# A change to a kernel

A Trainium2 kernel in raw Bass. Each change is traced through the code before it is run; then its result is given, and at the end why.

## The inputs

From the reference program:

~~~python
kernel_name = 'mk_conv_attn_hybrid_d4_conv_nchw128_9806b4'
~~~

The reference program's inputs, by name, type and shape:

~~~text
x: float32 [4, 128, 64, 64]
L0_conv_w_value: float32 [128, 128]
L0_conv_b_value: float32 [128]
L0_conv_w_off: float32 [128, 256]
L0_conv_b_off: float32 [256]
L0_conv_w_out: float32 [128, 128]
L0_conv_b_out: float32 [128]
L0_conv_bn_gamma: float32 [128]
L0_conv_bn_beta: float32 [128]
L0_conv_bn_mean: float32 [128]
L0_conv_bn_var: float32 [128]
L1_conv_lin1_w: float32 [128, 128]
L1_conv_lin1_b: float32 [128]
L1_conv_dw_w: float32 [128, 1, 3, 3]
L1_conv_dw_b: float32 [128]
L1_conv_fc_in_w: float32 [128, 32]
L1_conv_mam_in_w: float32 [2, 32, 257]
L1_conv_mam_conv_w: float32 [2, 192, 4]
L1_conv_mam_conv_b: float32 [2, 192]
L1_conv_mam_dt_bias: float32 [2, 1]
L1_conv_mam_A_log: float32 [2, 1]
L1_conv_mam_D: float32 [2, 1]
L1_conv_mam_norm_w: float32 [2, 64]
L1_conv_mam_out_w: float32 [2, 64, 32]
L1_conv_fc_out_w: float32 [32, 128]
L1_conv_bn_g: float32 [128]
L1_conv_bn_b: float32 [128]
L1_conv_conv4_w: float32 [128, 128]
L1_conv_conv4_b: float32 [128]
L2_attn_theta_attn: float32 [8]
L2_attn_phi_ffn: float32 [8]
L2_attn_w1: float32 [2048, 8]
L2_attn_b1: float32 [2048]
L2_attn_w2: float32 [128, 2048]
L2_attn_b2: float32 [128]
L2_attn_gamma1: float32 [128]
L2_attn_beta1: float32 [128]
L2_attn_gamma2: float32 [128]
L2_attn_beta2: float32 [128]
L2_ffn_router_w: float32 [128, 8]
L2_ffn_router_b: float32 [8]
L2_ffn_expert_w: float32 [8, 128, 128]
L2_ffn_expert_b: float32 [8, 128]
L3_attn_W1: float32 [256, 16]
L3_attn_b1: float32 [16]
L3_attn_w2: float32 [16, 1]
L3_attn_b2: float32 [1]
L3_ffn_router_w: float32 [128, 8]
L3_ffn_router_b: float32 [8]
L3_ffn_expert_w: float32 [8, 128, 128]
L3_ffn_expert_b: float32 [8, 128]
~~~

## The kernel

This version passes the check below. Parts that the changes do not touch are left out, as marked.

~~~python
from contextlib import ExitStack, contextmanager
import numpy as np
import concourse.bass as bass
from concourse import mybir
F32 = mybir.dt.float32
BF16 = mybir.dt.bfloat16
I32 = mybir.dt.int32
ACT = mybir.ActivationFunctionType
ALU = mybir.AluOpType
AX = mybir.AxisListType
P = 128
NB, HH, WW = 4, 64, 64
L = HH * WW
NT = L // P
BANK = 512
NEG = -1.0e30
G, K, OM = 8, 9, 32
# ... lines 18 to 24 left out
    before = p[:, None] <= p[None, :]
# ... lines 26 to 47 left out
def stage_semaphores(nc, tag):
    used = []
    def sem(name):
        used.append(nc.alloc_semaphore(tag + name))
        nc.gpsimd.sem_inc(used[-1], 1)
        return used[-1]
    yield sem
    nc.clear_and_free_semaphores(used)
    nc.all_engine_barrier()
class Chain:
    def __init__(self, eng, sem, base=0):
        self.eng, self.sem, self.base, self.n = eng, sem, base, 0
# ... lines 60 to 89 left out
def deform_near(nc, d, X, C, far_flag):
    tag = "near_"
    with stage_semaphores(nc, tag) as sem, ExitStack() as ctx:
        def sb(name, shape, dt=F32):
            return ctx.enter_context(nc.sbuf_tensor(tag + name, shape, dt))
# ... lines 95 to 129 left out
        block = ctx.enter_context(nc.Block())
        NU = 4 * NB
        NCC = NCL * NCL
        SHIFTS = [(cls, dy, dx) for cls in range(NCC) for dy in shifts_of(cls // NCL) for dx in shifts_of(cls % NCL)]
# ... lines 134 to 136 left out
        NGR = len(SIZES)
        G_FIRST = [sum(SIZES[:g]) for g in range(NGR + 1)]
# ... lines 139 to 148 left out
        FIRST_PIECES = [(0, 0, 8), (0, 8, 16), (0, 16, 24)]
# ... lines 150 to 158 left out
        prep = [("b", 0), ("o", 0, 1), ("o", 0, 0)] + [("v",) + z for z in FIRST_PIECES] + [("o", 0, 2)]
# ... lines 160 to 167 left out
        def _(sp):
            for b in range(NB):
                sp.dma_start(X[:, b * L:(b + 1) * L], d["x"][b].rearrange("c h w -> c (h w)")).then_inc(x_loaded[b], 16)
                if b == 0:
                    row = d["L0_conv_b_value"].rearrange("(a c) -> a c", a=1)
                    sp.dma_start(WF, d["L0_conv_w_off"]).then_inc(w_loaded, 16)
                    sp.dma_start(BRAW, d["L0_conv_b_off"].rearrange("(a c) -> a c", a=1)).then_inc(w_loaded, 16)
                    sp.dma_start(WV2[:, 0:P], d["L0_conv_w_value"]).then_inc(w_loaded, 16)
                    sp.dma_start(WV2[:, P:192], d["L0_conv_w_value"][:, 0:64]).then_inc(w_loaded, 16)
                    sp.dma_start(BR[:, 0:P], row).then_inc(w_loaded, 16)
                    sp.dma_start(BR[:, P:192], row[:, 0:64]).then_inc(w_loaded, 16)
                    sp.dma_start(C["all"], d["consts"]).then_inc(w_loaded, 16)
                    sp.dma_start(DC_[:, :], d["deform_consts"]).then_inc(c_loaded, 16)
                    sp.dma_start(WO2[:, 0, :], d["L0_conv_w_out"]).then_inc(c_loaded, 16)
                    for h in range(2):
                        sp.dma_start(WO2[64 * h:64 * h + 64, 1, :], d["L0_conv_w_out"][64 - 64 * h:128 - 64 * h, :]).then_inc(c_loaded, 16)
                    for i, n in enumerate(("b_out", "bn_gamma", "bn_beta", "bn_mean", "bn_var")):
                        sp.dma_start(COL[:, i:i + 1], d["L0_conv_" + n].rearrange("(c a) -> c a", a=1)).then_inc(c_loaded, 16)
            for b in range(NB):
                sp.wait_ge(x_loaded[b], 1 + 16)
            sp.wait_ge(w_loaded, 1 + 7 * 16)
            sp.wait_ge(c_loaded, 1 + 9 * 16)
        @block.gpsimd
        def _(pool):
# ... lines 192 to 217 left out
        def _(v):
# ... lines 219 to 241 left out
            for kind in range(3):
                for h in range(2):
                    src = slice(kind, 2 * K, 2) if kind < 2 else slice(2 * K, 3 * K)
# ... lines 245 to 260 left out
            def product(U, t):
                S, u, g = U * NSH + t, U % 4, group_of(t)
                gi, first = U * NGR + g, t == G_FIRST[g]
                _, dy, dx = SHIFTS[t]
# ... lines 265 to 313 left out
        def _(a):
# ... lines 315 to 423 left out
        def _(t):
# ... lines 425 to 518 left out
def deform_wide(nc, d, X, consts):
# ... lines 520 to 522 left out
    UT = NT // 2
    UN = UT * P
    GK = G * K
    with stage_semaphores(nc, tag) as sem, ExitStack() as ctx:
        def sb(name, shape, dt=F32):
            return ctx.enter_context(nc.sbuf_tensor(tag + name, shape, dt))
# ... lines 529 to 539 left out
        W = sb("shift_weights", [P, UT * G])
# ... lines 541 to 559 left out
        C, at = dict(consts), 0
# ... lines 561 to 566 left out
        loaded, cleared, bn_ready = sem("loaded"), sem("cleared"), sem("bn_ready")
# ... lines 568 to 571 left out
        ax_ready, hx_ready, pp_ready, w_ready = sem("ax_ready"), sem("hx_ready"), sem("pp_ready"), sem("w_ready")
# ... lines 573 to 575 left out
        prep, sq_ready = sem("vector_prep"), sem("sq_ready")
        block = ctx.enter_context(nc.Block())
# ... lines 578 to 580 left out
        def _(sp):
            sp.dma_start(X[:, :].rearrange("p (b n) -> p b n", b=NB), d["x"].rearrange("b c h w -> c b (h w)")).then_inc(loaded, 16)
            sp.dma_start(WV[:, :], d["L0_conv_w_value"]).then_inc(loaded, 16)
            sp.dma_start(WO[:, :], d["L0_conv_w_out"]).then_inc(loaded, 16)
            sp.dma_start(WF[:, :], d["L0_conv_w_off"]).then_inc(loaded, 16)
            sp.dma_start(BOFF[:, :], d["L0_conv_b_off"].partition_broadcast(P)).then_inc(loaded, 16)
            for i, n in enumerate(cols):
                sp.dma_start(COL[:, i:i + 1], d["L0_conv_" + n].rearrange("(c a) -> c a", a=1)).then_inc(loaded, 16)
            sp.dma_start(CW[:, :], d["wide_consts"]).then_inc(loaded, 16)
            sp.wait_ge(loaded, 1 + 16 * n_loads)
        @block.gpsimd
        def _(pool):
            pool.memset(VP[:, 0:L], 0.0).then_inc(cleared, 1)
            pool.memset(VP[:, 2 * L:3 * L], 0.0).then_inc(cleared, 1)
            pool.memset(ZR[:, :], 0.0).then_inc(cleared, 1)
        @block.vector
        def _(v):
# ... lines 598 to 670 left out
        def _(a):
# ... lines 672 to 719 left out
        def _(t):
# ... lines 721 to 776 left out
NC = NT
NJ = L // BANK
QC = BANK // P
RPB = BANK // WW
# ... lines 781 to 800 left out
def mamba_layer(nc, d, X, C):
    tag = "l1_"
    with stage_semaphores(nc, tag) as sem, ExitStack() as ctx:
        def sb(name, shape, dt=F32):
            return ctx.enter_context(nc.sbuf_tensor(tag + name, shape, dt))
        WP, PAD, OR = WW + 2, DC - 1, HH // 2 + 2
# ... lines 807 to 830 left out
        ECH = sb("chunk_decay", [P, 2, NC])
        ST = sb("stats", [P, NB * NJ, 6])
        MV, SC, SH, GB = sb("bn_mean_var", [P, 2]), sb("bn_scale", [P, 1]), sb("bn_shift", [P, 1]), sb("gate_bias", [P, 1])
        ps = ctx.enter_context(nc.psum_tensor(tag + "sums", [P, 8, BANK], F32))
        CUM, YB, HB = 4, 6, 7
        (loaded, cleared, nea_exp, wprep) = (sem(n) for n in ("loaded", "cleared", "exp_A", "weights_ready"))
# ... lines 837 to 849 left out
        block = ctx.enter_context(nc.Block())
# ... lines 851 to 899 left out
        def _(sp):
            sp.dma_start(WALL[:, :], d["mamba"][:, 0:n_w]).then_inc(loaded, 16)
            sp.dma_start(TAPS, d["mamba"][:, n_w:n_w + MAMBA_TAPS]).then_inc(loaded, 16)
            sp.wait_ge(cleared, 1 + 4)
            for m in range(NBLK):
                b, j = block_in(m)
                sp.wait_ge(s_ready, 1 + (b + 1) * NJ)
                if m:
                    sp.wait_ge(z_done, 1 + m)
                for r in range(2):
                    for k in range(DC):
                        o = j * BANK + (k if r == 0 else 2 * PAD - k)
                        sp.dma_start(S4[DM * k:DM * k + DM, r, :], S2[DM * b:DM * b + DM, o:o + BANK]).then_inc(s4_loaded, 16)
            sp.wait_ge(s4_loaded, 1 + NBLK * 2 * DC * 16)
        @block.gpsimd
        def _(pool):
            pool.memset(O1[:, :], 0.0).then_inc(cleared, 1)
            pool.memset(S2[:, 0:PAD], 0.0).then_inc(cleared, 1)
            pool.memset(S2[:, PAD + L:], 0.0).then_inc(cleared, 1)
            pool.memset(ONES[:, :], 1.0).then_inc(cleared, 1)
            pool.memset(MEAN64[:, :], 0.0).then_inc(cleared, 1)
            pool.wait_ge(cleared, 1 + 5)
            for r in range(2):
                pool.memset(MEAN64[DI * r:DI * r + DI, DI * r:DI * r + DI], 1.0 / DI).then_inc(cleared, 1)
            pool.wait_ge(wprep, 1 + 1)
            for q in range(NBLK):
                b, j = block_out(q)
                pool.wait_ge(dt_ready, 1 + 2 * b + 2)
                if q:
                    pool.wait_ge(cum_done, 1 + q)
                for r in range(2):
                    pool.tensor_tensor(R[:, r, :, :], C["tri_" + "fb"[r]].unsqueeze(1).to_broadcast([P, QC, P]),
                                       AV[:, b % 2, r, QC * j:QC * j + QC].unsqueeze(2).to_broadcast([P, QC, P]), ALU.mult).then_inc(r_ready, 1)
        @block.vector
        def _(v):
            taps = Chain(v, tap_sum)
            states = Chain(v, h_step)
            def state_sums(m):
# ... lines 938 to 956 left out
                first = 1 + QC * j + (-1 if r == 0 else 1)
# ... lines 958 to 972 left out
            def conv_taps(n, first, end):
# ... lines 974 to 982 left out
                for k in range(first, end):
                    src = O1v[:, s + k // 3:s + k // 3 + RPB, k % 3:k % 3 + WW]
# ... lines 985 to 998 left out
                v.tensor_scalar(DG[:, r, :], C["ident"], W["D"][:, r:r + 1], None, ALU.mult)
# ... lines 1000 to 1095 left out
        def _(a):
            a.wait_ge(loaded, 1 + 2 * 16)
            a.activation(NEA[:, :], W["A_log"], ACT.Exp).then_inc(nea_exp, 1)
            def lin1_rows(n):
                j = n % NJ
                s = 1 + RPB * (j % 4)
                src = bank("lin", n).rearrange("p (h w) -> p h w", w=WW)
# ... lines 1103 to 1105 left out
                ins = a.activation(O1v[:, s:s + RPB, 1:WW + 1], src, ACT.Identity, bias=W["lin1_b"])
                if j == 3:
                    ins = a.activation(O1v[:, 0, 1:WW + 1], src[:, RPB - 1, :], ACT.Identity, bias=W["lin1_b"])
                if j == 4:
                    ins = a.activation(O1v[:, OR - 1, 1:WW + 1], src[:, 0, :], ACT.Identity, bias=W["lin1_b"])
# ... lines 1111 to 1114 left out
            for g in range(STEPS):
# ... lines 1116 to 1132 left out
                if b is not None:
                    a.wait_ge(ncs_ready, 1 + 2 * b + 2)
                    a.activation(EL[:, b % 2, :, :], EL[:, b % 2, :, :], ACT.Exp)
                    for r in range(2):
                        h = slice(DI * r, DI * r + DI)
                        ins = a.activation(ECH[h, b % 2, :], bank("ct", b)[h, (2 + r) * NC:(3 + r) * NC], ACT.Exp)
# ... lines 1139 to 1151 left out
                if valid(q - 1):
                    b, j = block_out(q - 1)
                    a.wait_ge(out_done, 1 + q)
                    a.activation(S2[DM * b:DM * b + DM, PAD + j * BANK:PAD + (j + 1) * BANK], bank("out", q - 1)[DM * b:DM * b + DM, :], ACT.Copy).then_inc(s2_ready, 1)
# ... lines 1156 to 1171 left out
                if b is not None:
# ... lines 1173 to 1175 left out
                    a.activation(DE[:, :, :], DE[:, :, :], ACT.Exp, scale=-1.0).then_inc(de_ready, 1)
# ... lines 1177 to 1181 left out
                if valid(m):
# ... lines 1183 to 1186 left out
                    a.activation(XT[:, QC * j:QC * j + QC, :].rearrange("p c k -> p (c k)"), bank("tx", m), ACT.Copy).then_inc(xt_ready, 1)
# ... lines 1188 to 1195 left out
        def _(t):
# ... lines 1197 to 1202 left out
            def lin1(n):
                t.matmul(front("lin", n), W["lin1"], X[:, n * BANK:(n + 1) * BANK], start=True, stop=True).then_inc(lin_done, 1)
# ... lines 1205 to 1210 left out
            t.wait_ge(loaded, 1 + 2 * 16)
# ... lines 1212 to 1328 left out
TT = NB * NT
# ... lines 1330 to 1334 left out
        self.mean2, self.diff, self.var, self.std, self.scale, self.shift = (
            sb("norm_" + n, [P, TT]) for n in ("mean2", "diff", "var", "std", "scale", "shift"))
# ... lines 1337 to 1356 left out
        return a.activation(dst, src, ACT.Identity, bias=self.shift[:, bass.ds(tile + k, 1)], scale=self.scale[:, bass.ds(tile + k, 1)])
# ... lines 1358 to 1367 left out
def quantum_layer(nc, d, T, C, N):
    nf, NU, NQ, SET = 2048 // P, TT // 4, 4, 4
    with stage_semaphores(nc, "qa_") as sem, ExitStack() as ctx:
        def sb(name, shape, dt=F32):
            return ctx.enter_context(nc.sbuf_tensor("qa_" + name, shape, dt))
        V = sb("x1", [P, TT * P])
        W = sb("weights_in", [P, QW])
# ... lines 1375 to 1390 left out
        loaded, w_loaded, prep, phi_ready, cp_ready = (sem(n) for n in ("loaded", "weights_loaded", "prep", "phi_ready", "cos_phi_ready"))
        u_ready, angle_step, a_ready, cs_ready, cp_step, prod_ready, w_ready, v_ready = (sem(n) for n in (
# ... lines 1393 to 1401 left out
        block = ctx.enter_context(nc.Block())
# ... lines 1403 to 1408 left out
        def kept(n, q):
# ... lines 1410 to 1420 left out
        def _(sp):
            sp.dma_start(W[:, 20 * P:QW], d["quantum"][:, 20 * P:QW]).then_inc(loaded, 16)
            sp.dma_start(W[:, 0:20 * P], d["quantum"][:, 0:20 * P]).then_inc(w_loaded, 16)
            sp.wait_ge(loaded, 1 + 16)
            sp.wait_ge(w_loaded, 1 + 16)
        @block.gpsimd
        def _(pool):
# ... lines 1428 to 1432 left out
            def products(n):
                pool.wait_ge(cs_ready, 1 + n + 1)
                c = eights(CS[:, n % 2, :])
                for k in range(1, 8):
                    ins = pool.tensor_tensor(c[:, :, k], c[:, :, k], c[:, :, k - 1], ALU.mult)
                    if k < 7:
                        ins.then_inc(cp_step, 1)
                        pool.wait_ge(cp_step, 1 + 6 * n + k)
                    else:
                        ins.then_inc(prod_ready, 1)
            pool.memset(QS[:, :, :, :, :], 0.0).then_inc(prep, 1)
            pool.wait_ge(prep, 1 + 1)
            pool.memset(QS[:, :, :, :, 8:9], 1.0).then_inc(prep, 1)
            for t in TURNS:
# ... lines 1447 to 1456 left out
                if exists(t + 6):
                    n = t + 6
                    pool.wait_ge(sc0, 1 + n // 2 + 1)
                    if n >= 3:
                        pool.wait_ge(w_ready, 1 + n - 2)
# ... lines 1462 to 1473 left out
        def _(a):
            def store_q(n):
                a.wait_ge(qt_turned, 1 + n + 1)
                a.activation(QT[:, n % 2, :], qp[:, :], ACT.Copy).then_inc(qt_ready, 1)
# ... lines 1478 to 1482 left out
            def cosines(n):
                a.wait_ge(a_ready, 1 + n + 1)
                if n >= 2:
                    a.wait_ge(w_ready, 1 + n - 1)
                a.activation(CS[:, n % 2, :], A[:, n % 2, :], ACT.Sin, scale=TWOPI).then_inc(cs_ready, 1)
            def q_cosines(n):
# ... lines 1489 to 1491 left out
                a.activation(SQ[:, :], CQ[:, n % 2, :], ACT.Sin, scale=TWOPI).then_inc(sq_ready, 1)
            a.wait_ge(prep, 1 + 1)
            for t in TURNS:
                if t == -6:
                    a.wait_ge(phi_ready, 1 + 3)
                    a.activation(CP8[:, :], PH8, ACT.Sin, scale=TWOPI).then_inc(cp_ready, 1)
                for q in range(NQ):
                    if q == 0 and exists(t + 9):
                        a.wait_ge(token_turned, 1 + t + 10)
                        a.activation(T[:, cols(t + 9)], fp[:, :], ACT.Copy).then_inc(token_ready, 1)
# ... lines 1502 to 1524 left out
        def _(t_):
            def turn_q(n):
                t_.wait_ge(qs_ready, 1 + n + 1)
                if n:
                    t_.wait_ge(qt_ready, 1 + n)
# ... lines 1530 to 1532 left out
            def hidden(n, q):
                t_.wait_ge(w_loaded, 1 + 16)
                if q == 0:
                    t_.wait_ge(qt_ready, 1 + n + 1)
                if n or q:
                    by_a, by_v = kept(n, q - 1)
                    t_.wait_ge(ha, 1 + by_a)
                    t_.wait_ge(hv, 1 + by_v)
                for g in range(SET):
                    t_.matmul(hp[:, g, :], W1T[32 * g:32 * g + 9, q, :], QT[32 * g:32 * g + 9, n % 2, :], start=True, stop=True, tile_position=(32 * g, 0)).then_inc(h_ready, 1)
            def second(n, q):
                by_a, by_v = kept(n, q)
                t_.wait_ge(ha, 1 + by_a)
                t_.wait_ge(hv, 1 + by_v)
                if q == 0 and n >= 2:
                    t_.wait_ge(fs_ready, 1 + n - 1)
# ... lines 1549 to 1552 left out
            def turn_tokens(n):
                if n:
                    t_.wait_ge(token_ready, 1 + n)
                if exists(n - 11):
                    t_.wait_ge(vsum, 1 + n - 10)
# ... lines 1558 to 1560 left out
            def turn_out(n):
                t_.wait_ge(fs_ready, 1 + n + 1)
                t_.wait_ge(token_ready, 1 + min(n + 11, NU))
                if n:
                    t_.wait_ge(vsum, 1 + n)
# ... lines 1566 to 1568 left out
            t_.wait_ge(prep, 1 + 1)
# ... lines 1570 to 1584 left out
        def _(v):
# ... lines 1586 to 1594 left out
            def first_sum(n):
# ... lines 1596 to 1598 left out
                v.tensor_tensor(w[:, :, 1:8], u[:, :, 1:8], c[:, :, 1:8], ALU.add).then_inc(w_ready, 1)
                v.wait_ge(w_ready, 1 + n + 1)
# ... lines 1601 to 1630 left out
            def add_tokens(n):
                v.wait_ge(u3_ready, 1 + n + 1)
                v.tensor_tensor(T[:, cols(n)], T[:, cols(n)], U3[:, :], ALU.add).then_inc(t_sum, 1)
            v.wait_ge(prep, 1 + 2)
            v.wait_ge(loaded, 1 + 16)
# ... lines 1636 to 1640 left out
            for t in TURNS:
                for q in range(NQ):
# ... lines 1643 to 1675 left out
                    else:
                        if exists(t + 9):
                            v.wait_ge(token_ready, 1 + t + 10)
                            stats(t + 9, T, token_stats)
                        if t % 2 == 0 and exists(t + 8):
                            v.wait_ge(token_stats, 1 + t + 10)
                            N.moments(v, norm_ch, var0, 4 * (t + 8), 4 * (t + 10))
                        if t % 2 and exists(t + 4):
                            v.wait_ge(v_ready, 1 + t + 5)
                            N.moments(v, norm_ch, var1, 4 * (t + 3), 4 * (t + 5))
                        if exists(t + 2):
                            x1(t + 2)
            v.wait_ge(t_stats, 1 + NU)
            N.moments(v, norm_ch, var3)
            N.factors(v, norm_ch, std3)
EX = 8
# ... lines 1692 to 1707 stand in the diff
        GT_ = sb("gates", [P, 2, CK * EX])
        PRD, HS, SS = sb("weighted", [P, 2, BANK]), sb("half_sum", [P, 2 * P]), sb("quarter_sum", [P, 3, P])
        lg3, s13, s23 = (z[:, :].rearrange("p (t e) -> p t e", e=EX) for z in (LG, S1, S2))
        ep = ctx.enter_context(nc.psum_tensor(tag + "experts", [P, 2, 2, BANK], F32))
        up = ctx.enter_context(nc.psum_tensor(tag + "turned", [P, 2, BANK], F32))
        lp = ctx.enter_context(nc.psum_tensor(tag + "logit_sums", [P, BANK], F32))
        (loaded, prep, w_done, w_ready, un_ready, turned, ut_ready, lp_ready, lg_ready, gate_step, diff_ready, e_ready, gates) = (
            sem(n) for n in ("loaded", "prep", "weights_done", "weights_ready", "normed", "turned", "turned_stored", "logits", "logits_ready", "gate_step",
                             "gate_diff", "gate_exp", "gates_ready"))
# ... lines 1717 to 1722 stand in the diff
        def tokens(t):
            return T[:, (first + t) * P:(first + t + 1) * P]
        def gate(t, e):
            return GT_[:, t // CK % 2, t % CK * EX + e:t % CK * EX + e + 1]
# ... lines 1727 to 1734 stand in the diff
                sp.dma_start(dst, src).then_inc(loaded, 16)
            sp.wait_ge(loaded, 1 + 64)
# ... lines 1737 to 1752 stand in the diff
                    normalize(CG * c + k)
                pool.wait_ge(wa, 1 + t + 1)
                if t:
                    pool.wait_ge(ss_ready, 1 + t)
                pool.tensor_tensor(HS[:, :], PRD[:, t % 2, 0:2 * P], PRD[:, t % 2, 2 * P:4 * P], ALU.add).then_inc(hs_ready, 1)
                pool.wait_ge(hs_ready, 1 + t + 1)
                if t >= 3:
                    pool.wait_ge(t_ready, 1 + t - 2)
                pool.tensor_tensor(SS[:, t % 3, :], HS[:, 0:P], HS[:, P:2 * P], ALU.add).then_inc(ss_ready, 1)
        @block.tensor
        def _(t_):
            def turn(g):
# ... lines 1765 to 1773 stand in the diff
                if i == 0 and c:
                    t_.wait_ge(lg_ready, 1 + c)
# ... lines 1776 to 1794 stand in the diff
                    t_.wait_ge(ut_ready, 1 + CG * (t // CK + 1))
                if t >= 2:
                    t_.wait_ge(wv, 1 + t - 1)
                    t_.wait_ge(wa, 1 + t - 1)
                for h in range(2):
                    last = t_.matmul(ep[:, t % 2, h, :], UT[:, t // CK % 2, t % CK // 4, (t % 4) * P:(t % 4 + 1) * P],
                                     EWC[:, 4 * h:4 * h + 4, :].rearrange("p e c -> p (e c)"), start=True, stop=True)
                last.then_inc(e_out, 1)
                if c is not None:
                    if 1 <= k <= CG:
# ... lines 1805 to 1810 stand in the diff
                c, i = divmod(g, CG)
                a.wait_ge(turned, 1 + g + 1)
                if c >= 2:
                    a.wait_ge(e_out, 1 + CK * (c - 1))
                a.activation(UT[:, c % 2, i, :], up[:, g % 2, :], ACT.Copy).then_inc(ut_ready, 1)
# ... lines 1816 to 1825 stand in the diff
                a.wait_ge(e_out, 1 + t + 1)
                a.wait_ge(gates, 1 + t // CK + 1)
                if t >= 2:
                    a.wait_ge(hs_ready, 1 + t - 1)
                for e in range(4, EX):
                    last = a.activation(PRD[:, t % 2, (e - 4) * P:(e - 3) * P], ep[:, t % 2, 1, (e - 4) * P:(e - 3) * P], ACT.Copy, scale=gate(t, e))
                last.then_inc(wa, 1)
                if c is not None:
                    if 1 <= k <= CG:
# ... lines 1835 to 1842 stand in the diff
            def wide(m):
                return m[:, :].unsqueeze(2).to_broadcast([P, CK, EX])
            def keep_logits(c):
                v.wait_ge(lp_ready, 1 + CG * (c + 1))
                ch(v.tensor_copy(LG[:, :], lp[:, 0:CK * EX]))
                v.sem_inc(lg_ready, 1)
            def pick(sel, top, step):
                if step == 0:
                    ch(v.tensor_reduce(top[:, :], lg3, AX.X, ALU.max))
                elif step == 1:
                    ch(v.tensor_tensor(sel, lg3, wide(top), ALU.is_equal))
                elif step == 2:
                    ch(v.tensor_tensor(sel, sel, C["first"].unsqueeze(1).to_broadcast([P, CK, EX]), ALU.mult))
# ... lines 1856 to 1859 left out
            def gating(c, step):
# ... lines 1861 to 1880 left out
                else:
                    if c >= 2:
                        v.wait_ge(wa, 1 + CK * (c - 1))
                        v.wait_ge(wv, 1 + CK * (c - 1))
                    v.tensor_tensor(g3, s13, s23, ALU.add).then_inc(gates, 1)
            def finish(t):
                v.wait_ge(ss_ready, 1 + t + 1)
# ... lines 1888 to 1901 stand in the diff
            for t in range(NTL):
                c, k = slot(t)
                if t % CK == 0:
                    v.wait_ge(gates, 1 + t // CK + 1)
                v.wait_ge(e_out, 1 + t + 1)
                for e in range(4):
                    ins = v.scalar_tensor_tensor(tokens(t), ep[:, t % 2, 0, e * P:(e + 1) * P], gate(t, e), tokens(t), ALU.mult, ALU.add)
                    if e < 3:
                        ins.then_inc(sum_step, 1)
                    else:
                        ins.then_inc(wv, 1)
# ... lines 1913 to 1916 left out
                    if c is not None:
                        if k == CG + 2 and e == 2:
                            keep_logits(c)
                        if k >= CG + 3 and e in (1, 2):
                            gating(c, 2 * (k - CG - 3) + e - 1)
                    if e < 3:
                        v.wait_ge(sum_step, 1 + 3 * t + e + 1)
            for t in (NTL - 2, NTL - 1):
# ... lines 1925 to 1931 stand in the diff
CT_ = CHUNK // P
NCH = L // CHUNK
AW = 2 * 32 + P + 3
PREPARE, TURN = ("turn0", "turn1", "f0", "f1", "g"), ("out0", "out1")
def attention_rows(w):
    w1, h = np.asarray(w["W1"], np.float32), P
# ... lines 1938 to 1943 left out
GE = 4 * EX
STEPS, PERIOD = 18, 11
PLACES = 5
NGI = NT // 4
def expert_rows(w):
    ew = np.asarray(w["expert_w"], np.float32).transpose(1, 0, 2).reshape(P, EX * P)
# ... lines 1950 to 1956 stand in the diff
            return ctx.enter_context(nc.sbuf_tensor(tag + name, shape, dt))
        W = sb("weights_in", [P, AW])
        WG = W[:, 0:64].rearrange("p (j c) -> p j c", c=32)
        WF, B1C, W2C, B2C = W[:, 64:64 + P], W[:, 64 + P:65 + P], W[:, 65 + P:66 + P], W[:, 66 + P:67 + P]
        UN, UT, FR = sb("normed", [P, L]), sb("normed_T", [P, CHUNK]), sb("f_8_times", [P, 2, CHUNK])
        GB = sb("g_bias", [P, L // 8])
        TH = sb("tanh", [P, PLACES, 4 * CHUNK])
        ET = sb("weights", [P, 2, CHUNK])
        OT = UT
# ... lines 1966 to 1972 stand in the diff
        M1, M2, F1 = (sb(n, [P, 4]) for n in ("max1", "max2", "pick"))
        GT_ = sb("gates", [P, 2, GE])
        lg3, s13, s23 = (z[:, :].rearrange("p (t e) -> p t e", e=EX) for z in (LG, S1, S2))
        sp_ = ctx.enter_context(nc.psum_tensor(tag + "scores", [P, 2, CHUNK], F32))
        op = ctx.enter_context(nc.psum_tensor(tag + "out_sum", [P, CHUNK], F32))
        dp = ctx.enter_context(nc.psum_tensor(tag + "turned", [P, 2, BANK], F32))
        loaded, wready, un_ready = sem("loaded"), sem("weights_ready"), sem("un_ready")
# ... lines 1980 to 1984 left out
        (loaded_e, centring, mu_ready, sh_ready, gate_step, diff_ready, raised, sum_step, sent) = (sem(n) for n in (
            "experts_loaded", "centring_ready", "group_normed", "shift_ready", "gate_step", "gate_diff", "gate_exp", "expert_sum", "sent"))
# ... lines 1987 to 2000 left out
        def shape(n):
# ... lines 2002 to 2049 left out
        block = ctx.enter_context(nc.Block())
        @block.sync
        def _(sp):
            sp.dma_start(W[:, :], d["attention"]).then_inc(loaded, 16)
            for dst, a, b in ((EW, 0, EX * P), (EB, EX * P, 2 * EX * P), (RB[:, :, :].rearrange("p a e -> p (a e)"), 2 * EX * P, 2 * EX * P + 2 * EX)):
                sp.dma_start(dst, d["experts3"][:, a:b]).then_inc(loaded_e, 16)
            sp.wait_ge(loaded, 1 + 16)
            sp.wait_ge(loaded_e, 1 + 48)
            for b in range(NB - 1):
                sp.wait_ge(*free("x", NGI * b + NGI - 1))
                sp.dma_start(out.rearrange("b c h w -> b c (h w)")[b], T[:, b * L:(b + 1) * L]).then_inc(sent, 16)
            sp.wait_ge(sent, 1 + 16 * (NB - 1))
        @block.gpsimd
        def _(pool):
            def normalize(m):
                if m >= NCH:
                    pool.wait_ge(o_done, 1 + tiles.index((m // NCH * NCH - 1, (m % NCH + 1) * CT_ - 1)) + 1)
                for k in range(CT_):
                    t, at = m * CT_ + k, (m % NCH * CT_ + k) * P
                    last = pool.tensor_scalar(UN[:, at:at + P], T[:, t * P:(t + 1) * P], N.scale[:, t:t + 1], SHA[:, t:t + 1], ALU.mult, ALU.add)
                    if k % 4 == 3:
                        last.then_inc(un_ready, 1)
            def normalize_group(G):
                if G % NGI == 0:
                    pool.wait_ge(sh_ready, 1 + G // NGI + 2)
# ... lines 2075 to 2080 left out
            pool.wait_ge(sh_ready, 1 + 1)
# ... lines 2082 to 2094 left out
        def _(a):
            def exponents(n):
                m, j, diagonal, lo, w = shape(n)
                a.wait_ge(th_used, 1 + 4 * n + 4)
                if n >= 2:
                    a.wait_ge(o_done, 1 + n - 1)
                a.activation(ET[:, n % 2, 0:w], sp_[:, n % 2, 0:w], ACT.Exp, bias=B2C).then_inc(e_ready, 1)
            a.wait_ge(loaded, 1 + 16)
            a.activation(ET[:, 0, 0:1], B2C, ACT.Exp)
            for n in range(len(tiles)):
                m, j, diagonal, lo, w = shape(n)
                length = runs_at(w, diagonal)[1]
                for tt in range(4):
                    a.wait_ge(sum_ready, 1 + 4 * n + tt + 1)
                    a.activation(TH[:, (4 * n + tt) % PLACES, 0:length], TH[:, (4 * n + tt) % PLACES, 0:length], ACT.Tanh).then_inc(th_ready, 1)
                    if n and tt == (2 if w >= BANK else 3):
                        exponents(n - 1)
                    if (n, tt) in raise_gates:
                        a.wait_ge(diff_ready, 1 + raise_gates[n, tt] + 1)
                        a.activation(M1[:, :], M2[:, :], ACT.Exp).then_inc(raised, 1)
                    if m > NCH and m % NCH == 1 and j == 0 and tt == 1:
                        N.scalar(a, vv, ss, m // NCH, (m // NCH - 1) * NT, m // NCH * NT)
            exponents(len(tiles) - 1)
            N.scalar(a, vv, ss, NB, (NB - 1) * NT, TT)
        @block.tensor
        def _(t):
            def turn(m, h):
                name = f"turn{h}"
                t.wait_ge(un_ready, 1 + 2 * m + h + 1)
# ... lines 2124 to 2171 left out
            def centre(h):
                name = f"w{h}"
                t.wait_ge(loaded_e, 1 + 48)
                t.wait_ge(centring, 1 + 1)
                t.wait_ge(*bank_before(name, 0))
                t.matmul(bank(name, 0), CM[:, :], EW[:, h * BANK:(h + 1) * BANK], start=True, stop=True).then_inc(full(name, 0)[0], 1)
            def centre_router():
                t.wait_ge(*bank_before("wr", 0))
                t.matmul(bank("wr", 0)[:, 0:EX], CM[:, :], RB[:, 0, :], start=True, stop=True).then_inc(full("wr", 0)[0], 1)
# ... lines 2181 to 2186 left out
            def logits(G):
                t.wait_ge(*free("mt", G))
                t.wait_ge(*bank_before("ml", G))
                for k in range(4):
                    last = t.matmul(bank("ml", G)[:, k * EX:(k + 1) * EX], MT[:, G % 2, k * P:(k + 1) * P], RWC[:, :], start=True, stop=True)
                last.then_inc(full("ml", G)[0], 1)
            def experts(E):
                G, k, h = E // 8, E % 8 // 2, E % 2
                t.wait_ge(*bank_before("e", E))
                t.matmul(bank("e", E), MT[:, G % 2, k * P:(k + 1) * P], EWC[:, 4 * h:4 * h + 4, :].rearrange("p e c -> p (e c)"), start=True, stop=True).then_inc(full("e", E)[0], 1)
            def turn_back(G):
                t.wait_ge(*free("e", 8 * G + 7))
                t.wait_ge(*bank_before("x", G))
                for k in range(4):
                    last = t.transpose(bank("x", G)[:, k * P:(k + 1) * P], T[:, (4 * G + k) * P:(4 * G + k + 1) * P], C["ident"])
                last.then_inc(full("x", G)[0], 1)
            t.wait_ge(loaded, 1 + 16)
# ... lines 2204 to 2244 left out
        def _(v):
# ... lines 2246 to 2257 left out
            def fill(n, tt, E):
# ... lines 2259 to 2262 left out
                for q in range(4):
                    s = 32 * q * diagonal
                    key = 16 * j + 4 * q + tt
                    ins = v.tensor_scalar(TH[:, (4 * n + tt) % PLACES, at[q]:at[q] + w - s], FR[:, m % 2, lo + s:CHUNK], GB[:, key:key + 1], None, ALU.add)
                    if q == 3:
                        ins.then_inc(sum_ready, 1)
# ... lines 2269 to 2300 left out
            def keep_centred(h):
                name = f"w{h}"
                v.wait_ge(*full(name, 0))
                v.scalar_tensor_tensor(EWC[:, 4 * h:4 * h + 4, :].rearrange("p e c -> p (e c)"), EB[:, h * BANK:(h + 1) * BANK], 1.0 / P, bank(name, 0), ALU.mult, ALU.add).then_inc(free(name, 0)[0], 1)
            def keep_router():
                v.wait_ge(*full("wr", 0))
                v.scalar_tensor_tensor(RWC[:, :], RB[:, 1, :], 1.0 / P, bank("wr", 0)[:, 0:EX], ALU.mult, ALU.add).then_inc(free("wr", 0)[0], 1)
# ... lines 2308 to 2321 left out
                    gate_ch(v.tensor_tensor(sel, sel, C["first"].unsqueeze(1).to_broadcast([P, 4, EX]), ALU.mult))
# ... lines 2323 to 2361 left out
            def keep_back(G):
                v.wait_ge(*full("x", G))
                v.tensor_copy(T[:, 4 * G * P:4 * (G + 1) * P], bank("x", G)).then_inc(free("x", G)[0], 1)
            gate_ch, norm_ch, out_ch = Chain(v, gate_step), Chain(v, c2), Chain(v, out_step)
            v.tensor_scalar(SHA[:, :], N.shift[:, :], 1.0, None, ALU.add).then_inc(sh_ready, 1)
            v.tensor_scalar(CM[:, :], C["ident"], -1.0 / P, None, ALU.add).then_inc(centring, 1)
            v.wait_ge(loaded, 1 + 16)
# ... lines 2369 to 2377 left out
            for n in range(len(tiles)):
# ... lines 2379 to 2383 left out
                for tt in range(4):
# ... lines 2385 to 2415 left out
                    if m >= NCH and m % NCH == 0 and (i, tt) == (5, 1):
                        v.wait_ge(st_ready, 1 + 2 * m)
                        N.moments(v, norm_ch, vv, (m // NCH - 1) * NT, m // NCH * NT)
                    if m > NCH and m % NCH == 1 and (i, tt) == (2, 2):
# ... lines 2420 to 2422 left out
                        N.factors(v, norm_ch, ss, b + 1, b * NT, (b + 1) * NT)
                        v.tensor_scalar(SH1[:, :], N.shift[:, b * NT:(b + 1) * NT], 1.0, None, ALU.add).then_inc(sh_ready, 1)
            mask(len(tiles) - 2)
            mask(len(tiles) - 1)
            keep_out(NM - 1)
            for h in range(2):
                add_out(NM - 1, h)
# ... lines 2430 to 2467 stand in the diff
        n_c = sum(n for _, n in offsets.values())
        CT = ctx.enter_context(nc.sbuf_tensor("consts_sb", [P, n_c], F32))
        C = {n: CT[:, o:o + w] for n, (o, w) in offsets.items()}
        C["all"] = CT[:, :]
        FLAG = ctx.enter_context(nc.sbuf_tensor("far_flag", [P, 1], I32))
        deform_near(nc, d, X, C, FLAG[:, :])
        far = nc.values_load(FLAG[0:1, 0:1], min_val=0, max_val=1)
        with nc.If(far > 0):
            deform_wide(nc, d, X, C)
# ... lines 2477 to 2486 stand in the diff
    nc = _bacc.Bacc("TRN2", target_bir_lowering=False, num_devices=1)
    arrays, d = {}, {}
    parts = constants()
    offsets, at = {}, 0
    for n, a in parts.items():
        offsets[n] = (at, a.shape[1])
        at += a.shape[1]
# ... lines 2494 to 2497 left out
    arrays["in_experts3"] = expert_rows({n[7:]: np.asarray(x) for n, x in inputs.items() if n.startswith("L3_ffn_")})
# ... lines 2499 to 2508 left out
~~~

## The check

Each version is built for the chip and then run in the instruction-level simulator with its race detector on. The run must end, and the outputs must be finite and agree with the reference within bounds. A version can fail by a data race, a semaphore race, a deadlock, NaN or inf, wrong values, a read of memory that it has not written, or a refusal by the build. The simulator fills memory that was never written with NaN and refuses most reads of bytes that still belong to an earlier tile.

## Change 1, to the kernel above

~~~diff
--- before.py
+++ after.py
@@ -1692,16 +1692,20 @@
 BIG = 1.0e30
 CK = 16
 CG = CK // 4
-def moe_layer(nc, d, T, C, N, tag, last_norm, first=0):
+def moe_layer(nc, d, T, C, N, tag, first=0, kept=None, out=None):
     with stage_semaphores(nc, tag) as sem, ExitStack() as ctx:
         def sb(name, shape, dt=F32):
             return ctx.enter_context(nc.sbuf_tensor(tag + name, shape, dt))
         UT = sb("normed_T", [P, 2, CG, BANK])
         UN = sb("normed", [P, 2, BANK])
-        RW, EW = sb("router_w", [P, EX]), sb("expert_w", [P, EX, P])
-        RWC, EWC = sb("router_w_centred", [P, EX]), sb("expert_w_centred", [P, EX, P])
-        RB, EB = sb("router_b", [1, EX]), sb("expert_b", [1, EX * P])
-        CM, ON = sb("centring", [P, P]), sb("one_128th", [1, P])
+        if kept:
+            RWC, EWC = kept
+        else:
+            RW, EW = sb("router_w", [P, EX]), sb("expert_w", [P, EX, P])
+            RWC, EWC = sb("router_w_centred", [P, EX]), sb("expert_w_centred", [P, EX, P])
+            RB, EB = sb("router_b", [1, EX]), sb("expert_b", [1, EX * P])
+            CM, ON = sb("centring", [P, P]), sb("one_128th", [1, P])
+        UF = sb("first_normed", [P, CG, BANK])
         SH1 = sb("shift_plus_1", [P, TT])
         LG, S1, S2 = (sb(n, [P, CK * EX]) for n in ("logits", "first", "second"))
         M1, M2, F1 = (sb(n, [P, CK]) for n in ("max1", "max2", "pick"))
@@ -1717,6 +1721,7 @@
         (e_out, sum_step, wv, wa, hs_ready, ss_ready, t_ready, st_ready, c2, vv, ss) = (
             sem(n) for n in ("experts_out", "expert_sum", "added_by_vector", "weighted_by_scalar", "half_sums", "quarter_sums", "t_ready", "stats_ready",
                              "vector_norm", "var", "std"))
+        rw_done, rw_ready, sh_ready, back, stored, sent = (sem(n) for n in ("router_done", "router_ready", "shift_ready", "turned_back", "stored", "sent"))
         block = ctx.enter_context(nc.Block())
         NTL = TT - first
         NCK = NTL // CK
@@ -1727,8 +1732,19 @@
         def slot(t):
             c, k = divmod(t, CK)
             return (c + 1 if c + 1 < NCK else None), k
+        backs = {}
+        if out is not None:
+            for g in range(NTL // 4 - 1):
+                backs[max(4 * g + 6, NTL - CK + 2 * g + 1)] = g
         @block.sync
         def _(sp):
+            if out is not None:
+                for g in range(NTL // 4):
+                    sp.wait_ge(stored, 1 + g + 1)
+                    sp.dma_start(out[:, g * BANK:(g + 1) * BANK], T[:, first * P + g * BANK:first * P + (g + 1) * BANK]).then_inc(sent, 16)
+                sp.wait_ge(sent, 1 + 16 * (NTL // 4))
+            if kept:
+                return
             for dst, src in ((RW[:, :], d[tag + "router_w"]), (RB[:, :], d[tag + "router_b"].rearrange("(a e) -> a e", a=1)),
                              (EW[:, :, :], d[tag + "expert_w"].rearrange("e d c -> d e c")),
                              (EB[:, :], d[tag + "expert_b"].rearrange("(a e) c -> a (e c)", a=1))):
@@ -1737,16 +1753,15 @@
         @block.gpsimd
         def _(pool):
             def normalize(g):
-                if g >= 2:
+                if g >= CG + 2:
                     pool.wait_ge(turned, 1 + g - 1)
                 for k in range(4):
                     t = 4 * g + k
                     last = pool.tensor_scalar(UN[:, g % 2, k * P:(k + 1) * P], tokens(t), N.scale[:, first + t:first + t + 1], SH1[:, first + t:first + t + 1], ALU.mult, ALU.add)
                 last.then_inc(un_ready, 1)
-            pool.memset(ON[:, :], 1.0 / P).then_inc(prep, 1)
-            pool.wait_ge(prep, 1 + 3)
-            for g in range(CG):
-                normalize(g)
+            if not kept:
+                pool.memset(ON[:, :], 1.0 / P).then_inc(prep, 1)
+            pool.wait_ge(sh_ready, 1 + 1)
             for t in range(NTL):
                 c, k = slot(t)
                 if c is not None and k < CG:
@@ -1765,9 +1780,18 @@
                 t_.wait_ge(un_ready, 1 + g + 1)
                 if g >= 2:
                     t_.wait_ge(ut_ready, 1 + g - 1)
+                src = UF[:, g, :] if g < CG else UN[:, g % 2, :]
                 for k in range(4):
-                    last = t_.transpose(up[:, g % 2, k * P:(k + 1) * P], UN[:, g % 2, k * P:(k + 1) * P], C["ident"])
+                    last = t_.transpose(up[:, g % 2, k * P:(k + 1) * P], src[:, k * P:(k + 1) * P], C["ident"])
                 last.then_inc(turned, 1)
+            def turn_back(g):
+                n = NTL // 4 + g
+                t_.wait_ge(t_ready, 1 + 4 * g + 4)
+                if g >= 2:
+                    t_.wait_ge(stored, 1 + g - 1)
+                for k in range(4):
+                    last = t_.transpose(up[:, n % 2, k * P:(k + 1) * P], tokens(4 * g + k), C["ident"])
+                last.then_inc(back, 1)
             def logits(g):
                 c, i = divmod(g, CG)
                 t_.wait_ge(ut_ready, 1 + g + 1)
@@ -1776,19 +1800,21 @@
                 for k in range(4):
                     last = t_.matmul(lp[:, (4 * i + k) * EX:(4 * i + k + 1) * EX], UT[:, c % 2, i, k * P:(k + 1) * P], RWC[:, :], start=True, stop=True)
                 last.then_inc(lp_ready, 1)
-            t_.wait_ge(loaded, 1 + 64)
-            t_.wait_ge(prep, 1 + 3)
-            for h in range(2):
-                t_.matmul(ep[:, 0, h, :], CM[:, :], EW[:, 4 * h:4 * h + 4, :].rearrange("p e c -> p (e c)"), start=True, stop=False)
-                t_.matmul(ep[:, 0, h, :], ON[:, :], EB[:, h * BANK:(h + 1) * BANK], start=False, stop=True)
-            t_.matmul(ep[:, 1, 0, 0:EX], CM[:, :], RW[:, :], start=True, stop=False)
-            t_.matmul(ep[:, 1, 0, 0:EX], ON[:, :], RB[:, :], start=False, stop=True).then_inc(w_done, 1)
-            t_.wait_ge(w_ready, 1 + 3)
             for g in range(CG):
                 turn(g)
-                if g:
-                    logits(g - 1)
-            logits(CG - 1)
+            if not kept:
+                t_.wait_ge(loaded, 1 + 64)
+                t_.wait_ge(prep, 1 + 2)
+                t_.matmul(ep[:, 1, 0, 0:EX], CM[:, :], RW[:, :], start=True, stop=False)
+                t_.matmul(ep[:, 1, 0, 0:EX], ON[:, :], RB[:, :], start=False, stop=True).then_inc(rw_done, 1)
+                t_.wait_ge(rw_ready, 1 + 1)
+            for g in range(CG):
+                logits(g)
+            if not kept:
+                for h in range(2):
+                    t_.matmul(ep[:, 0, h, :], CM[:, :], EW[:, 4 * h:4 * h + 4, :].rearrange("p e c -> p (e c)"), start=True, stop=False)
+                    t_.matmul(ep[:, 0, h, :], ON[:, :], EB[:, h * BANK:(h + 1) * BANK], start=False, stop=True).then_inc(w_done, 1)
+                t_.wait_ge(w_ready, 1 + 2)
             for t in range(NTL):
                 c, k = slot(t)
                 if t % CK == 0:
@@ -1805,6 +1831,10 @@
                         turn(CG * c + k - 1)
                     if 2 <= k <= CG + 1:
                         logits(CG * c + k - 2)
+                if t in backs:
+                    turn_back(backs[t])
+            if out is not None:
+                turn_back(NTL // 4 - 1)
         @block.scalar
         def _(a):
             def store(g):
@@ -1816,10 +1846,15 @@
             def gate_exp(c):
                 a.wait_ge(diff_ready, 1 + c + 1)
                 a.activation(M1[:, :], M2[:, :], ACT.Exp).then_inc(e_ready, 1)
-            a.wait_ge(w_done, 1 + 1)
-            a.activation(EWC[:, 4:8, :].rearrange("p e c -> p (e c)"), ep[:, 0, 1, :], ACT.Copy).then_inc(w_ready, 1)
+            def store_back(g):
+                a.wait_ge(back, 1 + g + 1)
+                a.activation(T[:, (first + 4 * g) * P:(first + 4 * g + 4) * P], up[:, (NTL // 4 + g) % 2, :], ACT.Copy).then_inc(stored, 1)
             for g in range(CG):
                 store(g)
+            if not kept:
+                for h in range(2):
+                    a.wait_ge(w_done, 1 + h + 1)
+                    a.activation(EWC[:, 4 * h:4 * h + 4, :].rearrange("p e c -> p (e c)"), ep[:, 0, h, :], ACT.Copy).then_inc(w_ready, 1)
             gate_exp(0)
             for t in range(NTL):
                 c, k = slot(t)
@@ -1835,8 +1870,12 @@
                         store(CG * c + k - 1)
                     if k == 12:
                         gate_exp(c)
-            if last_norm:
+                if t - 1 in backs:
+                    store_back(backs[t - 1])
+            if out is None:
                 N.scalar(a, vv, ss)
+            else:
+                store_back(NTL // 4 - 1)
         @block.vector
         def _(v):
             ch = Chain(v, gate_step)
@@ -1888,14 +1927,19 @@
                 v.wait_ge(wv, 1 + t + 1)
                 v.tensor_tensor(tokens(t), tokens(t), SS[:, t % 3, :], ALU.add).then_inc(t_ready, 1)
             def statistics(t):
-                if last_norm:
+                if out is None:
                     v.wait_ge(t_ready, 1 + t + 1)
                     v.bn_stats(N.stats[:, 6 * (first + t):6 * (first + t) + 6], tokens(t)).then_inc(st_ready, 1)
-            v.tensor_scalar(CM[:, :], C["ident"], -1.0 / P, None, ALU.add).then_inc(prep, 1)
-            v.tensor_scalar(SH1[:, :], N.shift[:, :], 1.0, None, ALU.add).then_inc(prep, 1)
-            v.wait_ge(w_done, 1 + 1)
-            v.tensor_copy(RWC[:, :], ep[:, 1, 0, 0:EX]).then_inc(w_ready, 1)
-            v.tensor_copy(EWC[:, 0:4, :].rearrange("p e c -> p (e c)"), ep[:, 0, 0, :]).then_inc(w_ready, 1)
+            v.tensor_scalar(SH1[:, first:TT], N.shift[:, first:TT], 1.0, None, ALU.add).then_inc(sh_ready, 1)
+            v.wait_ge(sh_ready, 1 + 1)
+            for t in range(CK):
+                ins = v.tensor_scalar(UF[:, t // 4, t % 4 * P:(t % 4 + 1) * P], tokens(t), N.scale[:, first + t:first + t + 1], SH1[:, first + t:first + t + 1], ALU.mult, ALU.add)
+                if t % 4 == 3:
+                    ins.then_inc(un_ready, 1)
+            if not kept:
+                v.tensor_scalar(CM[:, :], C["ident"], -1.0 / P, None, ALU.add).then_inc(prep, 1)
+                v.wait_ge(rw_done, 1 + 1)
+                v.tensor_copy(RWC[:, :], ep[:, 1, 0, 0:EX]).then_inc(rw_ready, 1)
             keep_logits(0)
             for step in range(18):
                 gating(0, step)
@@ -1925,7 +1969,7 @@
                 finish(t)
                 statistics(t)
             v.wait_ge(t_ready, 1 + NTL)
-            if last_norm:
+            if out is None:
                 v.wait_ge(st_ready, 1 + NTL)
                 N.vector(v, Chain(v, c2), vv, ss)
 CHUNK = 2 * BANK
@@ -1950,7 +1994,7 @@
     eb = np.broadcast_to(np.asarray(w["expert_b"], np.float32).reshape(1, EX * P), (P, EX * P))
     rb = np.broadcast_to(np.asarray(w["router_b"], np.float32).reshape(1, EX), (P, EX))
     return np.ascontiguousarray(np.concatenate([ew, eb, np.asarray(w["router_w"], np.float32), rb], axis=1))
-def attention_and_experts(nc, d, T, C, N, out):
+def attention_and_experts(nc, d, T, C, N, RWC, EWC, out):
     tag = "aa_"
     with stage_semaphores(nc, tag) as sem, ExitStack() as ctx:
         def sb(name, shape, dt=F32):
@@ -1966,7 +2010,7 @@
         SHA, ST4 = sb("attention_shift_plus_1", [P, TT]), sb("sums_stats", [P, 24])
         D2, RD, MD = (sb(n, [P, 4]) for n in ("denominators_twice", "denominators_inv", "minus_part"))
         W2S = sb("w2_spread", [P, 4, 32])
-        EWC, RWC, RB, CM = sb("expert_w_centred", [P, EX, P]), sb("router_w_centred", [P, EX]), sb("router_in", [P, 2, EX]), sb("centring", [P, P])
+        RB, CM = sb("router_in", [P, 2, EX]), sb("centring", [P, P])
         MU, MT, SH1 = sb("group_normed", [P, BANK]), sb("group_T", [P, 2, BANK]), sb("shift_plus_1", [P, NT])
         EW, EB = MT[:, :, :].rearrange("p a n -> p (a n)"), FR[:, 1, :]
         LG, S1, S2 = (sb(n, [P, GE]) for n in ("logits", "first", "second"))
@@ -2430,38 +2474,6 @@
             v.wait_ge(st_ready, 1 + 2 * NM)
             N.moments(v, norm_ch, vv, (NB - 1) * NT, TT)
             N.factors(v, norm_ch, ss, NB, (NB - 1) * NT, TT)
-def to_channels(nc, T, C, out, image):
-    with stage_semaphores(nc, "out_") as sem, ExitStack() as ctx:
-        XB = ctx.enter_context(nc.sbuf_tensor("out_block", [P, 2, BANK], F32))
-        tp = ctx.enter_context(nc.psum_tensor("out_psum", [P, 2, BANK], F32))
-        copied, turned, stored, sent = (sem(n) for n in ("copied", "turned", "stored", "sent"))
-        with nc.Block() as block:
-            @block.gpsimd
-            def _(pool):
-                with pool.Fori(0, NT // 8) as i:
-                    for r in range(2):
-                        pool.wait_ge(turned, 1 + i * 2)
-                        pool.tensor_copy(XB[:, r, :], T[:, bass.ds(i * 2 * BANK + (image * L + r * BANK), BANK)]).then_inc(copied, 1)
-            @block.tensor
-            def _(t):
-                with t.Fori(0, NT // 8) as i:
-                    for r in range(2):
-                        t.wait_ge(copied, 1 + i * 2 + r + 1)
-                        t.wait_ge(stored, 1 + i * 2)
-                        for k in range(4):
-                            last = t.transpose(tp[:, r, k * P:(k + 1) * P], XB[:, r, k * P:(k + 1) * P], C["ident"])
-                        last.then_inc(turned, 1)
-            @block.vector
-            def _(v):
-                with v.Fori(0, NT // 8) as i:
-                    for r in range(2):
-                        v.wait_ge(turned, 1 + i * 2 + r + 1)
-                        v.tensor_copy(T[:, bass.ds(i * 2 * BANK + (image * L + r * BANK), BANK)], tp[:, r, :]).then_inc(stored, 1)
-            @block.sync
-            def _(sp):
-                sp.wait_ge(stored, 1 + NT // 4)
-                sp.dma_start(out.rearrange("b c h w -> b c (h w)")[image], T[:, image * L:(image + 1) * L]).then_inc(sent, 16)
-                sp.wait_ge(sent, 1 + 16)
 def build(nc, d, out, offsets):
     with ExitStack() as ctx:
         X = ctx.enter_context(nc.sbuf_tensor("x_rows", [P, NB * L], F32))
@@ -2477,10 +2489,10 @@
         mamba_layer(nc, d, X, C)
         N = Norm(lambda n, shape: ctx.enter_context(nc.sbuf_tensor(n, shape, F32)))
         quantum_layer(nc, d, X, C, N)
-        moe_layer(nc, d, X, C, N, "L2_ffn_", True)
-        attention_and_experts(nc, d, X, C, N, out)
-        moe_layer(nc, d, X, C, N, "L3_ffn_", False, TT - NT)
-        to_channels(nc, X, C, out, NB - 1)
+        moe_layer(nc, d, X, C, N, "L2_ffn_")
+        RWC, EWC = (ctx.enter_context(nc.sbuf_tensor("last_" + n, shape, F32)) for n, shape in (("router_w_centred", [P, EX]), ("expert_w_centred", [P, EX, P])))
+        attention_and_experts(nc, d, X, C, N, RWC, EWC, out)
+        moe_layer(nc, d, X, C, N, "L3_ffn_", TT - NT, (RWC, EWC), out.rearrange("b c h w -> b c (h w)")[NB - 1])
 def kernel(**inputs):
     import concourse.bacc as _bacc
     from concourse.bass_utils import run_bass_kernel_spmd as _run
~~~

### Trace

1. Hunks in order.
 - Signature: `first`, `kept`, `out` replace `last_norm`. `RWC, EWC` may come from the caller. New buffer `UF` [P, CG, BANK].
 - New semaphores `rw_done, rw_ready, sh_ready, back, stored, sent`.
 - `backs` table, and a sync queue that stores `out` and returns early when `kept`.
 - Pool: `normalize` waits only from `g >= CG + 2`. The loop normalizing groups 0..3 goes, and `sh_ready` replaces the `prep` wait.
 - PE: `turn` reads `UF` for g < 4. `turn_back` is new. The weight matmuls are split and moved.
 - ACT: `store_back`, and both `EWC` halves.
 - DVE: writes `SH1`, writes `UF` with `un_ready` increments, then `CM` and `RWC`.
 - `attention_and_experts` takes `RWC, EWC`; `to_channels` is removed; `build` is rewired.

2. Allocation of the kept weights. `RWC` and `EWC` enter `build`'s stack after the L2 call and before attention. Attention writes them through `keep_router` and `keep_centred`, and L3 reads them after that stage's `nc.all_engine_barrier()`. L3 with `kept` makes no `RW`, `EW`, `RB`, `EB`, `CM` or `ON`; every use of these sits under `if not kept` or after `if kept: return`. This closes. `UF` adds 8 KiB per partition; with `X` at 64 KiB, the stage's printed buffers do not come near the limit.

3. Sync queue. L2 has `out` None and `kept` None, so it performs the four loads, 64 in total, and `sp.wait_ge(loaded, 1 + 64)`. L3 waits `stored` at 2, 3, ... 9 and sends one 512-column group each time; the last wait is `sent` ≥ 1 + 128. The engine that increments `stored` is ACT alone, in order, and ScalarE is strict FIFO. This closes.

4. Weight matmuls in L2. Can `prep` reach 3 early? It has two increments, the pool memset of `ON` and the DVE write of `CM`, and PE waits for `1 + 2`, the sum of both. The router result goes to `ep[:, 1, 0, 0:EX]`, DVE copies it and raises `rw_ready`, which PE awaits before `logits(0)` and hence before expert t = 1 reuses that bank. The expert halves go to `ep[:, 0, 0]` and `ep[:, 0, 1]`; ACT copies each after `w_done` 2 and 3, and PE awaits `w_ready` 3 before t = 0. DVE reaches the `rw_done` wait after its `UF` writes, and PE needs only those and ACT's stores first, so there is no cycle.

5. Turning back, L3: `NTL` = 32, `NCK` = 2. `backs` has g = 0 at max(6, 17) = 17, then 19, 21, 23, 25, 27, and g = 6 at 30; g = 7 runs after the loop. At t = 17, `turn_back(0)` uses `up` bank 8 % 2 = 0, last used by group 6, whose `ut_ready` was awaited by `logits(6)` at t = 5. Bank 1 likewise follows group 7. From g = 2, `stored` ≥ g covers group g − 2. `t_ready` ≥ 1 + 28 for g = 6 asks for tokens up to 27, while the experts are at 30. ACT overwrites those tokens only after `back`, so no earlier reader is left. This closes.

6. The `UN` slots. Groups 4 and 5 are the first writers of slots 0 and 1, since groups 0..3 now live in `UF`; group 6 waits `turned` ≥ 1 + 5, the end of turn 4. PE completes matmuls in program order, so that threshold stands. This closes.

7. `SH1` and pool. DVE writes `SH1[:, first:TT]`, then `.then_inc(sh_ready, 1)`, and both pool and DVE wait `sh_ready` ≥ 2. The producer is ordered for both.

8. The `un_ready` count. Before the change pool alone raised it, in group order, so value 1 + g + 1 meant group g. Now DVE raises it for groups 0..3 (`if t % 4 == 3: ins.then_inc(un_ready, 1)`) and pool raises it in `normalize` (`last.then_inc(un_ready, 1)`). Does anything hold pool's first increment until DVE's fourth?

9. Pool's path: `pool.memset(ON...)` if not kept, `pool.wait_ge(sh_ready, 1 + 1)`, then t = 0. In L2, `NTL` is `TT` = 128, `NCK` = 8, and `slot(0)` gives c = 1, k = 0. `k < CG` holds, so `normalize(4)` runs. Its guard `if g >= CG + 2` is 4 ≥ 6, false, so there is no wait. It issues four `tensor_scalar` and raises `un_ready`. Only afterwards comes `pool.wait_ge(wa, 1 + t + 1)`, which holds `normalize(5)` until ACT has weighted token 0. So exactly one pool increment is loose during the prologue.

10. DVE passes the same `sh_ready` value and writes sixteen tiles, with increments after 4, 8, 12 and 16. Nothing orders pool's increment against those four. PE waits in `turn(0)` for `un_ready` ≥ 2, `turn(1)` for 3, `turn(2)` for 4, `turn(3)` for 5. Pool's increment can stand in for any of them: if it lands first, `turn(0)` reads `UF[:, 0, :]` unwritten; if it lands after DVE's second, value 4 is met while group 2 is still being written.

11. Could another wait save it? `turn(2)` also waits `ut_ready` ≥ 2, which speaks of group 0 only. `turn(0)` and `turn(1)` have no second wait. Engines are independent instruction streams synchronised only by semaphores, as the Trainium skill's big-picture page states, so DVE's shorter work gives no order. The same prologue recurs in L3, where c = 1 exists because `NCK` = 2.

12. Consequence by schedule: pool's four operations run beside DVE's sixteen, so pool's increment plausibly falls between DVE's. A later `turn` may then read `UF` too early, which would also be a data race. On every schedule the wait values can be met by either engine's increments, with no order between them.

13. Weighing. Weights, turn-back, `UN` reuse and output stores close on their own waits. The remaining fault is `un_ready`, raised by both DVE and pool unordered while PE waits on intermediate values. The ambiguity of the wait is present regardless of timing; the early read of `UF` depends on timing. The expected first failure is a semaphore race in the L2 expert layer's opening turns, with a data race on `UF` as the alternative.

Verdict before the run: it fails with a semaphore race (chance of passing: 5 in 100).

### Result

The version failed with a semaphore race.

~~~text
SemaphoreRace: PE (I-29514) waits for semaphore $104 L2_ffn_normed >= 2, which can be met by Pool (I-28571) (incremented it to 1), DVE (I-31409) (incremented it to 2) and also by Pool (I-28571) (incremented it to 1), DVE (I-31409) (incremented it to 2), DVE (I-31413) (incremented it to 3), DVE (I-31417) (incremented it to 4), DVE (I-31421) (incremented it to 6): on hardware the wait may pass after either.
~~~

## Trying a fix

Steps 8 to 11 found this: semaphore $104 `L2_ffn_normed` is `un_ready`, and PE's `>= 2` is `turn(0)`. The repair orders pool's first counted increment after DVE's four; one pool wait does that and keeps all counts, since DVE's `UF` writes never wait for pool.

~~~diff
--- before.py
+++ after.py
@@ -1763,4 +1763,5 @@
                 pool.memset(ON[:, :], 1.0 / P).then_inc(prep, 1)
             pool.wait_ge(sh_ready, 1 + 1)
+            pool.wait_ge(un_ready, 1 + CG)
             for t in range(NTL):
                 c, k = slot(t)
~~~

Pool reaches `normalize(4)` only at `un_ready` 5, so values 2 to 5 come from DVE in order and 6 onward from pool, in L2 and L3 alike. DVE needs only its own `sh_ready` increment to get there, so no cycle arises. No buffer or semaphore is added. The remaining risk is a second fault hidden behind this one, perhaps in the new turn-back or in left-out lines; the printed waits there close. Chance of passing: 88 in 100.

The patched version passed the check.

The pass confirms that DVE's four increments, followed by pool's, leave each wait on `un_ready` unambiguous in the simulator; the patched version was not run on a chip. The patch cures the fault but adds more order than needed: in both layers `normalize(4)` can no longer run beside DVE's `UF` writes, although it reads none of them. A semaphore of DVE's own for groups 0 to 3, awaited in `turn`, would keep that overlap; the waits on `un_ready` for the later groups would then have to count `CG` fewer increments.

## Why change 1 failed

The rule that decides the case is the message's: a wait must not be able to pass on one set of increments or on another. An increment that a wait does not count is safe when it is ordered after the wait, or after the increments that the wait counts; it races only when it is ordered after neither. The patch orders pool's increments after all four of DVE's, which are those that `turn(0)` to `turn(3)` count.

A chip would be exposed too (not run): the Trainium skill's big-picture page says engines are synchronised only through semaphores, so PE could transpose a `UF` group before DVE writes it.

The trace in hindsight. Steps 8 to 11 decided it and hold on the two unordered producers. Step 12's guess that pool's increment lands between DVE's fits the missing 5, which is likely `normalize(4)`.

Step 1 is false in "`first`, `kept`, `out` replace `last_norm`": `first=0` was already there; only `kept` and `out` are new. Step 5 is false in "`logits(6)` at t = 5": `CG * c + k - 2` is 6 at k = 4, so t = 4; `logits(7)` is at t = 5. Its closure stands. Step 11 is false in "DVE's shorter work": DVE writes sixteen tiles against pool's four, as step 12 counts; that nothing orders the two stands. Step 4's "PE needs only those and ACT's stores first" leaves out `loaded` and `prep`, which PE also awaits before it raises `rw_done`; neither depends on `rw_done`, so there is still no cycle.

The data race on `UF`, step 13's alternative, has the same cause and does not appear in the patched version. The pass shows no fault in the new weights, turn-back and store paths in the simulator.

To carry over. When a change moves part of a producer's work to another engine, list every increment of the semaphore it raises; if two engines now raise it with no order between them, a wait on an intermediate count no longer says which data is ready.
